# A change to a kernel

A Trainium2 kernel in Tile. Each change is traced through the code before it is run; then its result is given, and at the end why.

## The inputs

From the reference program:

~~~python
kernel_name = 'mk_macaron_d4_jaxref_r8_278f67'
~~~

The reference program's inputs, by name, type and shape:

~~~text
L0_attn_x: float32 [1, 2048, 128]
L0_attn_Wq: float32 [128, 1024]
L0_attn_Wk: float32 [128, 256]
L0_attn_Wv: float32 [128, 256]
L0_attn_Wconv: float32 [1536, 4]
L0_attn_Wa: float32 [128, 16]
L0_attn_Walpha: float32 [128, 16]
L0_attn_Wb: float32 [128, 4]
L0_attn_A_log: float32 [16]
L0_attn_dt_bias: float32 [16]
L0_attn_norm_w: float32 [64]
L0_attn_Wo: float32 [1024, 128]
L0_ffn_router_w: float32 [8, 128]
L0_ffn_router_b: float32 [8]
L0_ffn_expert_w: float32 [8, 128, 128]
L0_ffn_expert_b: float32 [8, 128]
L1_attn_W_in: float32 [128, 384]
L1_attn_b_in: float32 [384]
L1_attn_W_out: float32 [128, 128]
L1_attn_b_out: float32 [128]
L1_ffn_rw1: float32 [128, 128]
L1_ffn_rb1: float32 [128]
L1_ffn_rw2: float32 [128, 8]
L1_ffn_rb2: float32 [8]
L1_ffn_we1: float32 [8, 128, 512]
L1_ffn_be1: float32 [8, 512]
L1_ffn_we2: float32 [8, 512, 128]
L1_ffn_be2: float32 [8, 128]
L2_attn_guidance_trajectories: float32 [64, 128]
L2_ffn_router_gate: float32 [8, 128]
L2_ffn_w_gate: float32 [8, 512, 128]
L2_ffn_router_up: float32 [8, 128]
L2_ffn_w_up: float32 [8, 512, 128]
L2_ffn_router_down: float32 [8, 512]
L2_ffn_w_down: float32 [8, 128, 512]
L3_attn_a: float32 [128]
L3_attn_b: float32 [128]
L3_attn_w_out: float32 [128, 128]
L3_attn_b_out: float32 [128]
L3_ffn_router_w: float32 [128, 16]
L3_ffn_wg_r: float32 [16, 128, 32]
L3_ffn_wu_r: float32 [16, 128, 32]
L3_ffn_wd_r: float32 [16, 32, 128]
L3_ffn_wg_s: float32 [2, 128, 64]
L3_ffn_wu_s: float32 [2, 128, 64]
L3_ffn_wd_s: float32 [2, 64, 128]
~~~

## The kernel

This version passes the check below. Parts that the changes do not touch are left out, as marked.

~~~python
from contextlib import ExitStack
import numpy as np
import concourse.bass as bass
import concourse.tile as tile
from concourse import bass_utils, mybir
from concourse._compat import with_exitstack
F32 = mybir.dt.float32
BF16 = mybir.dt.bfloat16
AF = mybir.ActivationFunctionType
ALU = mybir.AluOpType
AX = mybir.AxisListType
PSUM = bass.MemoryType.PSUM
DRAM = bass.MemoryType.DRAM
P = 128
T = 2048
NT = T // P
BLK = 512
NB = T // BLK
# ... lines 19 to 22 left out
class Net:
    def __init__(self, ctx, tc, ins):
        self.tc, self.nc, self.ins = tc, tc.nc, ins
        nc = self.nc
        self.cpool = ctx.enter_context(tc.tile_pool(name="const", bufs=1))
        self.x = self.keep("x", [P, T])
        for b in range(NB):
            nc.sync.dma_start(self.x[:, blk(b)], ins["xT"][:, blk(b)])
        c = self.load("c128", [P, C_END])
        self.vec = self.load("vec", [P, V_END])
        self.row = self.keep("row", [P, R_END])
        nc.sync.dma_start(self.row, ins["row"].partition_broadcast(P))
        self.ident = c[:, C_ID : C_ID + P]
        self.upto = c[:, C_M : C_M + P]
        self.band = c[:, C_PT : C_PT + 3 * P].rearrange("p (k s) -> p k s", k=3)
        self.sela = c[:, C_SA : C_SA + 64].rearrange("p (i r) -> p i r", i=2)
        self.rev = {8: c[:, C_R8 : C_R8 + 8], 16: c[:, C_R16 : C_R16 + 16]}
        self.ident_bf = self.half("ident_bf", self.ident)
        with self.tc.tile_pool(name="sel", bufs=1) as pool:
            for name in ("sel8", "sel16"):
                sel = self.load(name, list(_SHAPES[name]), pool, tag="sel")
                setattr(self, name, self.half(f"{name}_bf", sel, P))
        self.avg = self.keep("avg", [P, P])
        nc.vector.memset(self.avg, 1.0 / P)
        self.center = self.keep("center", [P, P])
        self.quarter = self.keep("quarter", [P, 4, P])
        nc.gpsimd.memset(self.quarter, 0.0)
        for i in range(4):
            nc.gpsimd.memset(self.quarter[32 * i : 32 * i + 1, i, :], 1.0)
        nc.vector.tensor_tensor(self.center, self.ident, self.avg, ALU.subtract)
        self.eps = self.keep("eps", [P, 2])
        nc.vector.memset(self.eps[:, 0:1], 1e-5)
        nc.vector.memset(self.eps[:, 1:2], 1e-6)
    def keep(self, name, shape):
        return self.cpool.tile(shape, F32, tag=name, name=name)
    def half(self, name, src, rows=None, pool=None):
# ... lines 59 to 64 left out
    def load(self, name, shape, pool=None, tag=None):
        t = (pool or self.cpool).tile(shape, F32, tag=tag or name, name=name)
        self.nc.sync.dma_start(t, self.ins[name])
        return t
    def col(self, at):
        return self.vec[:, at : at + 1]
    def layernorm(self, pool):
        nc, tc = self.nc, self.tc
        xn = pool.tile([P, T], F32, tag="xn", name="xn")
        with tc.tile_pool(name="ln_s", bufs=2) as sp, tc.tile_pool(
# ... lines 75 to 96 left out
    def norm(self, sp, bank, b, xn=None, temp=None, wait=1):
# ... lines 98 to 129 left out
    def first_of_max(self, sp, l, E, k, oh=None):
# ... lines 131 to 143 left out
    def weights(self, sp, l, E, mode):
# ... lines 145 to 152 left out
        if mode != "top1":
# ... lines 154 to 156 left out
            _, oh2 = self.first_of_max(sp, l2, E, 2)
# ... lines 158 to 177 left out
    def rows_in_parts(self, sp, bank, cmb, rows):
# ... lines 179 to 193 left out
        ct = rows(3 * n, BF16)
# ... lines 195 to 197 left out
    def rows_stored(self, bank, cmb, ct, dp):
# ... lines 199 to 205 left out
        d = dp.tile([16, BLK], F32, tag="ct", name="rt_cd", bufs=4)[0:n]
# ... lines 207 to 209 left out
    def logits(self, sp, bank, src, w, E, bias=None):
# ... lines 211 to 218 left out
        if bias is None:
# ... lines 220 to 240 left out
        except StopIteration as end:
            return end.value
def blk(b):
    return slice(b * BLK, (b + 1) * BLK)
def tok(b, i):
    return slice(b * BLK + i * P, b * BLK + (i + 1) * P)
# ... lines 247 to 254 stand in the diff
        self.kp = ctx.enter_context(net.tc.tile_pool(name="f_r", bufs=1))
        self.dp = ctx.enter_context(net.tc.tile_pool(name="f_d", bufs=1, space=DRAM))
        self.kept, self.turn = {}, {}
    def rows(self, n, dtype):
        if n not in self.kept:
            count = 2 if dtype == BF16 else 1
            self.kept[n] = [
                self.kp.tile([P, BLK], dtype, tag=f"ct{n}{k}", name=f"f_ct{n}{k}") for k in range(count)
            ]
            for t in self.kept[n]:
                self.net.nc.gpsimd.memset(t, 0.0)
            self.turn[n] = 0
        self.turn[n] += 1
        return self.kept[n][self.turn[n] % len(self.kept[n])]
    def temp(self, name):
        return self.sp.tile([P, BLK], F32, tag="t", name=name, bufs=self.temps)
    def work(self, name):
        if not self.works:
            return self.temp(name)
        return self.sp.tile([P, BLK], F32, tag="j", name=name, bufs=self.works)
# ... lines 275 to 281 stand in the diff
        return self.pp.tile([P, BLK], F32, tag="y", name=name, bufs=1)
    def bank(self, name):
        return self.pp.tile([P, BLK], F32, tag="sm", name=name, bufs=self.small)
    def bank2(self, name):
        return self.pp.tile([P, 2 * BLK], BF16, tag="sm", name=name, bufs=self.small)
    def norm(self, b, xn=None, temp=None, wait=1):
        return self.net.norm(self.sp, self.bank, b, xn, temp, wait)
    def logits(self, src, w, E, bias=None):
        return self.net.logits(self.sp, self.bank, src, w, E, bias)
    def router(self, l, E, mode, rows=None):
        cmb = yield from self.net.weights(self.sp, l, E, mode)
        return (yield from self.net.rows_in_parts(self.sp, self.bank2, cmb, rows or self.rows))
    def stored(self, l, E, mode):
        cmb = yield from self.net.weights(self.sp, l, E, mode)
        return (yield from self.net.rows_stored(self.bank, cmb, self.work("f_cf"), self.dp))
    def fetch(self, place, d, first):
        rows = d[first : first + 4].rearrange("e t -> (e t)")
        self.net.nc.sync.dma_start(place.rearrange("p e t -> p (e t)"), rows.partition_broadcast(P))
        return place
    def spread(self, sel, ct):
        cb = self.pp.tile([P, BLK], F32, tag="cb", name="cb", bufs=4 - self.small)
        self.net.nc.tensor.matmul(cb, lhsT=sel, rhs=ct, start=True, stop=True)
        return cb
    def run(self, steps):
        steps[0].head()
        for step, after in zip(steps, steps[1:] + [None]):
            if after is not None:
                after.head()
            step.body()
class Step:
    def __init__(self, head, body):
        made = []
        self.head = lambda: made.append(whole(head()))
        self.body = lambda: whole(body(made[0]))
class Weave:
    def __init__(self, slack, beside):
        self.slack, self.beside = slack, beside
        self.clock, self.active, self.waiting = 0, [], []
        self.done, self.made, self.late = set(), {}, None
        self.requests = []
    def job(self, name, after, parts, slack=None):
        self.waiting.append((name, set(after), parts, slack))
    def request(self, name, after, may, bring):
        self.requests.append((name, after, may, bring))
    def start(self, name, parts, slack):
        self.active.append([self.clock, name, parts(), slack])
    def step(self, job):
        try:
            job[0] = self.clock + next(job[2]) + (self.slack if job[3] is None else job[3])
        except StopIteration as end:
            self.made[job[1]] = end.value
            self.done.add(job[1])
            self.active.remove(job)
    def pump(self):
        for each in list(self.waiting):
            count = sum(job[3] is None for job in self.active)
            if each[1] <= self.done and (each[3] is not None or count < self.beside):
                self.waiting.remove(each)
                self.start(each[0], *each[2:])
        for job in list(self.active):
            if self.clock >= job[0]:
                self.step(job)
        while self.requests and self.requests[0][1] in self.done and self.requests[0][2]():
            name, _, _, bring = self.requests.pop(0)
            bring()
            self.done.add(name)
    def finish(self, needs):
        while not needs <= self.done:
            mine = [job for job in self.active if job[1] in needs]
            if mine:
                self.step(mine[0])
                continue
            mine = [each for each in self.waiting if each[0] in needs]
# ... lines 355 to 357 left out
            elif self.late is not None:
# ... lines 359 to 367 left out
    def end_late(self):
        (name, parts), self.late = self.late, None
        whole(parts)
        self.done.add(name)
    def run(self, bodies):
        for name, needs, body in bodies:
            if self.late is not None and self.late[0][0] != name[0]:
                self.end_late()
            self.finish(set(needs))
            parts, count = body(), 0
            for more in parts:
                self.clock += 1
                count += 1
                if more == "late":
                    self.late = name, parts
                    break
                if count == 2 and self.late is not None:
                    self.end_late()
                self.pump()
            else:
                self.done.add(name)
        if self.late is not None:
            self.end_late()
# ... lines 391 to 409 left out
def gated_attention(net, w):
    nc, tc = net.nc, net.tc
    with ExitStack() as ctx:
        kp = ctx.enter_context(tc.tile_pool(name="ga_k", bufs=1))
        xn = net.layernorm(kp)
        pp = ctx.enter_context(tc.tile_pool(name="ga_p", bufs=2, space=PSUM))
        def half(name, src, rows=None):
            return net.half(f"ga_{name}", src, rows, kp)
        with tc.tile_pool(name="ga_c", bufs=1) as cp:
# ... lines 419 to 422 left out
        sp = ctx.enter_context(tc.tile_pool(name="ga_s", bufs=2))
# ... lines 424 to 435 left out
        for each in diags:
            for d in each:
                nc.gpsimd.memset(d.rearrange("p b c d -> p (b c d)"), 0.0)
        def temp(name):
# ... lines 440 to 442 left out
        def rows_of(parts, n, name):
# ... lines 444 to 447 left out
        def small(tag, n):
# ... lines 449 to 522 left out
        def prepare(b, out):
# ... lines 524 to 553 left out
            rows = sp.tile([12, BLK], BF16, tag="krows", name="ga_krows", bufs=1)
# ... lines 555 to 572 left out
        def chunk(b, i, p, made):
# ... lines 574 to 623 left out
            if not last:
# ... lines 625 to 642 left out
                st = state[:, p]
# ... lines 644 to 703 left out
        def output(b, made):
# ... lines 705 to 753 left out
        for _ in prepare(0, made[0]):
            pass
        for b in range(NB):
# ... lines 757 to 760 left out
            active = []
            while todo or active:
                if todo and len(active) < 4:
                    active.append(todo.pop(0))
                active = [s for s in active if next(s, active) is not active]
                next(beside, None)
                next(beside, None)
            for _ in beside:
                pass
        for _ in output(NB - 1, made[NB - 1]):
            pass
def moe_silu(net, fl, w):
    nc = net.nc
    def routed(xn, router):
        r_ps = fl.bank("f1_r_ps")
        nc.tensor.matmul(r_ps, lhsT=w["rw1"], rhs=xn, start=True, stop=True)
        r1 = fl.work("f1_r1")
# ... lines 778 to 780 left out
        l = yield from fl.logits(src, w["rw2"], 8, net.row[:, R_RB2 : R_RB2 + 8])
        return (yield from router(l, 8, "top2"))
    def body(b, xn, weights):
# ... lines 784 to 807 left out
        spread, biases = weights()
# ... lines 809 to 822 left out
        t = fl.temp("f1_t")
# ... lines 824 to 826 left out
def silu_steps(net, fl, w, more):
    routed, products = moe_silu(net, fl, w)
    def head(b):
        xn = yield from fl.norm(b)
        return xn, (yield from routed(xn, fl.router))
    def body(b, made):
        xn, ct = made
        spread = lambda e: fl.spread(net.sel8[:, e, :], ct)
        beside = more.get(b, iter(()))
        for _ in products(b, xn, lambda: (spread, lambda y: net.biases(y, w["be2"], ct, True))):
            next(beside, None)
            yield
        for _ in beside:
            pass
    return [Step(lambda b=b: head(b), lambda made, b=b: body(b, made)) for b in range(NB)]
class Slots:
    HT, TILES = 2 * BLK // P, 2 * 2 * BLK // P + 7
    def __init__(self, net, w, ctx):
        nc, tc = net.nc, net.tc
        self.net, self.w = net, w
        kp = self.kp = ctx.enter_context(tc.tile_pool(name="s_k", bufs=1))
        dp = self.dp = ctx.enter_context(tc.tile_pool(name="s_d", bufs=1, space=DRAM))
        keep = lambda name, shape, dtype=F32: kp.tile(shape, dtype, tag=name, name=f"s_{name}")
        n, m = self.HT, self.TILES
        w["be2f"] = keep("be2f", [8, P])
        nc.sync.dma_start(w["be2f"], net.ins["be2"][0:8])
        self.run = keep("run", [P, 8, n])
        nc.vector.memset(self.run, 1.0)
        nc.vector.memset(self.run[:, :, 0:1], 0.0)
        one = keep("one", [P, 24])
        nc.vector.memset(one, 1.0)
        self.one = one
        self.number = keep("number", [P, 24])
        nc.vector.tensor_tensor_scan(self.number, one, one, -1.0, ALU.mult, ALU.add)
        self.full = keep("full", [P, 8])
        nc.vector.tensor_scalar(self.full, self.number[:, 0:8], float(P), None, ALU.mult)
        self.oh = [keep(f"oh{k}", [P, 2, n, 8]) for k in range(2)]
        self.cmb = [keep(f"cmb{k}", [P, n, 8]) for k in range(2)]
        self.share = [keep(f"share{k}", [P, 2, n]) for k in range(2)]
# ... lines 866 to 871 stand in the diff
            nc.sync.dma_start(
                d.rearrange("(s r) d -> s (r d)", s=m).rearrange("s (k c) -> s k c", c=BLK),
                zeros.unsqueeze(1).to_broadcast([m, P * P // BLK, BLK]),
            )
        self.rows_of = {}
    def route(self, b, sp, bank, temp, held):
        nc, net, w = self.net.nc, self.net, self.w
        k, at = b // 2, slice(4 * (b % 2), 4 * (b % 2) + 4)
        xn = yield from net.norm(sp, bank, b, temp("s_xn"), temp, 3)
# ... lines 881 to 884 left out
        r = temp("s_r")
# ... lines 886 to 889 left out
        xt = self.rows_of[b] = held("s_xt")
# ... lines 891 to 893 left out
        l = yield from net.logits(sp, bank, src, w["rw2"], 8, net.row[:, R_RB2 : R_RB2 + 8])
# ... lines 895 to 898 left out
        mx, _ = net.first_of_max(sp, l, 8, 1, oh1)
# ... lines 900 to 921 left out
    def sort(self, k, bank, temp):
        nc, net, n = self.net.nc, self.net, self.HT
        oh = self.oh[k]
        space = temp("s_sort")
        m, total, before = (space[:, i * n * 8 : (i + 1) * n * 8] for i in range(3))
# ... lines 927 to 930 left out
        tiles = lambda a: a.rearrange("p (t e) -> p t e", e=8)
# ... lines 932 to 940 left out
        nc.vector.tensor_tensor_scan(
            before, self.run.rearrange("p e t -> p (e t)"), total, 0.0, ALU.mult, ALU.add
# ... lines 943 to 963 left out
        slot = self.slot[k]
        nc.vector.tensor_copy(slot, place.rearrange("p j t -> p (j t)"))
        for t in range(n):
            rows = self.rows_of[2 * k + t // 4][:, t % 4 * P : (t % 4 + 1) * P]
            for j in range(2):
                at = slot[:, j * n + t : j * n + t + 1]
                nc.gpsimd.indirect_dma_start(self.xd[k], bass.IndirectOffsetOnAxis(at, 0), rows, None)
# ... lines 971 to 979 left out
    def load(self, k, fl):
        nc = self.net.nc
        places = [fl.mid("s_x") for _ in range(2)]
        places = [p[:, i, :] for p in places for i in range(4)]
        for at, tiles in zip(places, self.groups()):
            n = len(tiles) * P
            nc.sync.dma_start(
                at[:, 0:n].rearrange("p (s d) -> p s d", d=P),
                self.xd[k][tiles[0] * P : tiles[0] * P + n].rearrange("(s p) d -> p s d", p=P),
            )
        return places
        yield
    def body(self, k, behind):
        nc, net, fl, w = self.net.nc, self.net, behind.fl, self.w
        if k == 0:
            behind.free -= 3
            self.wide = [fl.wide("s_w") for _ in range(3)]
        xs = behind.weave.made["loaded", 0, k]
        groups = self.groups()
        weights = lambda s: self.wide[s // 2 % 2][:, s % 2 * 2 : s % 2 * 2 + 2, :].rearrange("p a b -> p (a b)")
        biases, turned, sums = {}, {}, {}
        def fetch(s):
# ... lines 1002 to 1005 left out
            nc.vector.tensor_copy(weights(s), src)
# ... lines 1007 to 1009 left out
        def turn(g):
# ... lines 1011 to 1016 left out
            turned[g] = fl.temp("s_xf")
            nc.scalar.copy(turned[g][:, 0:n], ps[:, 0:n])
        def first(s):
            ps = fl.h("s_h_ps")
            x = turned[s // 4][:, s % 4 * P : (s % 4 + 1) * P]
            for c in range(4):
                at = slice(c * P, (c + 1) * P)
                nc.tensor.matmul(ps[:, at], lhsT=weights(s)[:, at], rhs=x, start=True, stop=True)
# ... lines 1025 to 1028 left out
        def second(s):
# ... lines 1030 to 1034 left out
            for c in range(4):
                at = slice(c * P, (c + 1) * P)
                nc.tensor.matmul(
                    y, lhsT=h[:, at], rhs=weights(s)[:, 512 + c * P : 512 + (c + 1) * P], start=c == 0, stop=c == 3
                )
            if s == groups[g][-1]:
                n = len(groups[g]) * P
                ys = fl.temp("s_ys")
# ... lines 1043 to 1060 left out
        if k:
            behind.free += 3
    def combine(self, b, fl):
        nc, net, n = self.net.nc, self.net, self.HT
        k, first = b // 2, 4 * (b % 2)
        got = [fl.work(f"s_g{j}") for j in range(2)]
# ... lines 1067 to 1075 left out
        ct = fl.work("s_ct")[0:8]
# ... lines 1077 to 1089 left out
        yield 2
        xb = net.x[:, blk(b)]
        nc.vector.tensor_tensor(xb, ps, xb, ALU.add)
        yield 1
class FullAttention:
    K, KS = 72, 75
    BETWEEN = 16
# ... lines 1097 to 1103 stand in the diff
        self.qd = [dp.tile([4, 3, 32, BLK], BF16, name=f"fa_qd{b}") for b in range(NB)]
        self.kd = [dp.tile([3, P, BLK], BF16, name=f"fa_kd{b}") for b in range(NB)]
        self.dd = slots.dp.tile([NB, 16, BLK], F32, tag="dd", name="fa_dd")
        self.dr = slots.dp.tile([NB, 16, BLK], F32, tag="dr", name="fa_dr")
        self.one = kp.tile([3, BLK], BF16, tag="one", name="fa_one")
        nc.gpsimd.memset(self.one, 1.0)
        self.zero = kp.tile([3, BLK], BF16, tag="zero", name="fa_zero")
        nc.gpsimd.memset(self.zero, 0.0)
        w.update(Weights(net, kp, ["wqk", "wv1"]))
        o = kp.tile([P, NB - 1, BLK], F32, tag="o", name="fa_o")
        self.heads_of = [o[:, b, :] for b in range(NB - 1)]
        self.heads_of.append(slots.kp.tile([P, BLK], F32, tag="o3", name="fa_o3"))
        self.xn = kp.tile([P, T], F32, tag="xn", name="fa_xn")
        self.stacks, self.values_of, self.shifted, self.max_of = {}, {}, {}, {}
        self.late, self.late_max = [], None
        self.tiles = self.first_pass()
    def narrow(self, name):
        return self.pp.tile([P, BLK], F32, tag=self.tag, name=name, bufs=self.banks)
    def project(self, b, bank, sp, temp):
        nc, net, w = self.net.nc, self.net, self.w
# ... lines 1124 to 1127 left out
        def split(f, name):
            parts = sp.tile([P, 3, BLK], BF16, tag="fa_parts", name=name)
            split3(nc, parts, f, temp("fa_f_r"))
# ... lines 1131 to 1135 left out
        f = temp("fa_f")
# ... lines 1137 to 1144 left out
        f = temp("fa_f")
# ... lines 1146 to 1152 left out
    def in_front(self, fl):
        self.pp, self.tag, self.banks = fl.pp, "sm", 2
        self.first_values = self.values(0)
        def all_of(b):
            yield from self.project(b, fl.h, fl.sp, fl.temp)
            next(self.first_values)
            yield
        def beside():
            yield from fl.norm(2, self.xn[:, blk(2)])
            yield from all_of(2)
            for _ in range(48):
                next(self.tiles)
                yield
        steps = [
            Step(lambda b=b: fl.norm(b, self.xn[:, blk(b)]), lambda _, b=b: all_of(b)) for b in range(2)
        ]
        return steps, beside()
    def load_keys(self, g, b):
        nc = self.net.nc
        if b == 0:
            ks = self.ep.tile([self.KS, NB, 4, BLK], BF16, tag="ks", name="fa_ks")
            self.stacks[g] = ks
            nc.sync.dma_start(
                ks[self.K : self.KS].rearrange("p b h t -> p (b h) t"),
                self.one.unsqueeze(1).to_broadcast([3, 4 * NB, BLK]),
            )
        ks = self.stacks[g]
        for j in range(3):
            rows = self.kd[b][j, 32 * g : 32 * g + 32].rearrange("(f h) t -> f (h t)", h=4)
            nc.sync.dma_start(
                ks[24 * j : 24 * j + 24, b].rearrange("p h t -> p (h t)"),
                rows.unsqueeze(0).to_broadcast([3, 8, 4 * BLK]),
            )
    def load_queries(self, g, b):
        nc, K = self.net.nc, self.K
        qs = self.ep.tile([self.KS, 4, BLK], BF16, tag="qs", name="fa_qs", bufs=5)
        self.shifted[g, b] = qs
        rows = self.qd[b][g].rearrange("i (f h) t -> (i f) (h t)", h=4)
        nc.sync.dma_start(
            qs[0:K].rearrange("p h t -> p (h t)"), rows.unsqueeze(0).to_broadcast([3, 24, 4 * BLK])
        )
        nc.sync.dma_start(qs[K : self.KS], self.zero.unsqueeze(1).to_broadcast([3, 4, BLK]))
    def values(self, g):
        nc, net = self.net.nc, self.net
        v = self.ep.tile([P, NT, P], F32, tag="v", name="fa_v")
        self.values_of[g] = v
        for b in range(NB):
            ps = self.narrow("fa_v_ps").rearrange("p (i c) -> p i c", i=4)
            for i in range(4):
                nc.tensor.matmul(
                    ps[:, i, :],
                    lhsT=self.xn[:, tok(b, i)],
                    rhs=self.w["wv1"][:, g, :],
                    start=True,
                    stop=True,
                )
            bv = net.row[:, R_BV + g * P : R_BV + (g + 1) * P]
            nc.vector.tensor_tensor(
                v[:, 4 * b : 4 * b + 4, :], ps, bv.unsqueeze(1).to_broadcast([P, 4, P]), ALU.add
            )
            yield
    def tile(self, u, k):
        nc = self.net.nc
        g, b = self.units[u]
        if k == 0:
            self.max_of[u] = self.ep.tile([P, 4, 4, NB], F32, tag="mx", name="fa_mx", bufs=3)
        mx, qs, ks = self.max_of[u], self.shifted[g, b], self.stacks[g]
        c, h, i = k // 16, k // 4 % 4, k % 4
        s1 = self.narrow("fa_s1")
        nc.tensor.matmul(
            s1, lhsT=qs[:, h, i * P : (i + 1) * P], rhs=ks[:, c, h, :], start=True, stop=True
        )
        nc.vector.tensor_reduce(mx[:, h, i, c : c + 1], s1, AX.X, ALU.max)
        if k == 63:
            nm = self.ep.tile([P, 16], F32, tag="nm", name="fa_nm")
            nc.vector.tensor_reduce(
                nm, self.max_of.pop(u).rearrange("p h i c -> p (h i) c"), AX.X, ALU.max, negate=True
            )
            self.late_max = self.shift(qs, nm)
    def shift(self, qs, nm):
        nc, K = self.net.nc, self.K
        ps = self.narrow("fa_m_ps")[0:16, 0:P]
# ... lines 1235 to 1243 left out
    def first_pass(self):
        units, split = self.units, self.BETWEEN
        order = [(0, k) for k in range(48)] + [(1, k) for k in range(split)]
        order += [(0, k) for k in range(48, 64)] + [(1, k) for k in range(split, 64)]
        order += [(u, k) for u in range(2, len(units)) for k in range(64)]
        since, more = 0, iter(())
        for u, k in order:
            self.tile(u, k)
            since += 1
            if k == 63:
# ... lines 1254 to 1267 stand in the diff
            yield
        for _ in self.late_max:
            pass
    def weighted(self, g, b):
        nc = self.net.nc
        ks, qs, v = self.stacks[g], self.shifted.pop((g, b)), self.values_of[g]
# ... lines 1274 to 1280 left out
        for n in range(NT):
            exs = []
            for half in range(2):
# ... lines 1284 to 1296 left out
                exs.append(ex)
            yield 1
            self.flush()
            self.late.append(lambda n=n, exs=exs: sums(n, exs))
        def gather():
            avs = self.temp("fa_avs")
# ... lines 1303 to 1308 left out
        self.late.append(gather)
    def flush(self):
        for each in self.late:
            each()
        self.late.clear()
    def temp(self, name):
        return self.sp.tile([P, BLK], F32, tag="t", name=name, bufs=4)
    def output(self, b, sp, bank, temp):
        nc, net = self.net.nc, self.net
# ... lines 1318 to 1329 stand in the diff
        nc.tensor.matmul(y, lhsT=self.w["wout1"], rhs=den, start=True, stop=True)
        yield 2
        xb = net.x[:, blk(b)]
        nc.vector.scalar_tensor_tensor(xb, y, net.col(V_BO), xb, ALU.add, ALU.add)
        yield 1
    def run(self):
        tc = self.net.tc
        with ExitStack() as ctx:
            self.sp = ctx.enter_context(tc.tile_pool(name="fa_s", bufs=2))
            self.pp = ctx.enter_context(tc.tile_pool(name="fa_p", bufs=1, space=PSUM))
            self.tag, self.banks = "n", 3
            with tc.manual_schedule(engines={mybir.EngineType.PE, mybir.EngineType.DVE}):
                def last_block():
                    b = NB - 1
                    yield from self.net.norm(self.sp, self.narrow, b, self.xn[:, blk(b)])
                    yield from self.project(b, self.narrow, self.sp, self.temp)
                for tiles in last_block():
                    for _ in range(tiles):
                        next(self.tiles)
                next(self.first_values)
                while self.late_max is None:
# ... lines 1351 to 1386 stand in the diff
        self.last = kp.tile([P, 1], F32, tag="last", name="g_last")
        self.before = kp.tile([P, P + 1], F32, tag="before", name="g_before")
        self.scanned = kp.tile([P, 1], F32, tag="scanned", name="ss_last")
        self.mids, self.halves, self.weighed = {}, {}, {}
        self.free = 4
        self.places = None
    def constants(self):
        nc, net, gt = self.net.nc, self.net, self.w["gt"]
        gsq = self.fl.work("g_gsq")[0:64, 0:P]
# ... lines 1396 to 1409 left out
    def norm(self, b, xn=None):
        fl = self.fl
        if xn is None:
            xn = fl.sp.tile([P, BLK], F32, tag="xn", name="ln_xn", bufs=3)
        return fl.norm(b, xn, fl.work, 3)
    def run(self):
        fl = self.fl
        weave = self.weave = Weave(2, 2)
        order = [("slots", 0, k) for k in range(2)]
# ... lines 1419 to 1422 left out
        order += [("glu", 0, 0), ("down", 1, 3)] + [("glu", 0, b) for b in range(1, NB)]
        order += [("glu", 1, b) for b in range(NB)]
        self.in_slots(weave)
# ... lines 1426 to 1429 left out
        keep = [each for each in order if each[0] not in ("down", "slots") and each[:2] != ("glu", 1)]
        bodies = []
        for b in range(NB):
            norm = lambda b=b: self.norm(b, self.fl.work("ln_xt"))
            weave.job(("scanned", 0, b), [("glu", 0, b)], norm)
            after = [("scanned", 0, b), "constants"] + ([("scan", 0, b - 1)] if b else [])
            weave.job(("scan", 0, b), after, lambda b=b: self.scan(b))
        for name in order:
            kind, k, b = name
            after = keep[: max(keep.index(name) - 2, 0)][-1:] if name in keep else []
            if kind == "slots":
                bodies.append((name, [("loaded", 0, b)], lambda k=b: self.slots.body(k, self)))
            elif kind == "in":
                after = after + rests[kind, k](b)
                weave.job(("head", k, b), after, lambda b=b: self.in_head(b))
                for what, first in (("gate", 0), ("up", 8)):
                    self.request(what, name, ("head", k, b), first)
                    weave.job((what, k, b), [(what, "all", k, b)], lambda a=(what, k, b): self.scale(*a), 0)
                bodies.append((name, [("gate", k, b)], lambda k=k, b=b: self.inner(k, b)))
            elif kind == "down":
                weave.job(("turn", k, b), [("in", k, b)], lambda k=k, b=b: self.down_head(k, b))
                self.request("mid", name, ("turn", k, b), 0)
                weave.job(("mid", k, b), [("mid", "half", k, b)], lambda k=k, b=b: self.lead(k, b), 0)
                bodies.append((name, [("mid", k, b), ("mid", "all", k, b)], lambda k=k, b=b: self.down(k, b)))
                if k == 0:
                    after = [name, "constants"] + ([("guided", 0, b - 1)] if b else [])
                    weave.job(("guided", 0, b), after, lambda b=b: self.guided(b))
            else:
                after = after + rests[kind, k](b)
                after += [("down", 1, 3)] if k else [("down", 1, 2)] if b > 1 else []
                weave.job(("last", k, b), after, lambda k=k, b=b: self.glu_input(k, b))
                weave.job(("routed", k, b), [("last", k, b)], lambda k=k, b=b: self.glu_head(k, b))
                bodies.append((name, [("last", k, b)], lambda k=k, b=b: self.glu(k, b)))
        ET = mybir.EngineType
        with self.net.tc.manual_schedule(engines={ET.PE, ET.DVE, ET.Activation}):
            weave.run(bodies)
    def request(self, what, name, after, first):
        _, k, b = name
        place = self.halves[what, k, b] = []
        def bring(half):
            d = self.weave.made[after][1]
            place.append(self.fl.fetch(self.fl.wide("f2_xs"), d, first + 4 * half))
            self.free -= 1
        for half in range(2):
            self.weave.request(
                (what, ("half", "all")[half], k, b), after, lambda: self.free > 0, lambda h=half: bring(h)
            )
    def in_slots(self, weave):
# ... lines 1478 to 1489 stand in the diff
    def in_head(self, b):
        fl = self.fl
        xn = yield from self.norm(b)
        l = yield from fl.logits(lambda i: xn[:, i * P : (i + 1) * P], self.w["rgu2"], 8)
        ct, d = yield from fl.stored(l, 8, "top2")
        return xn, d
    def scale(self, what, k, b):
        yield 10
        xn = self.weave.made["head", k, b][0]
# ... lines 1499 to 1502 left out
    def inner(self, k, b):
        nc, fl, w, weave = self.net.nc, self.fl, self.w, self.weave
        mid = self.mids[k, b] = fl.mid("f2_mid")
        for what, wt in (("gate", w["wg2"]), ("up", w["wu2"])):
            weave.finish({(what, k, b)})
            halves = self.halves.pop((what, k, b))
            for c in range(4):
# ... lines 1510 to 1520 left out
                if what == "gate":
                    nc.scalar.activation(mid[:, c, :], ps, AF.Silu)
                else:
                    nc.vector.tensor_tensor(mid[:, c, :], mid[:, c, :], ps, ALU.mult)
# ... lines 1525 to 1527 left out
    def down_head(self, k, b):
        nc, net, fl, mid = self.net.nc, self.net, self.fl, self.mids[k, b]
        ps = fl.bank("f2_lt_ps")
        for c in range(4):
            nc.tensor.matmul(
                ps[32 * c : 32 * c + 32], lhsT=self.w["rd2"][:, c, :], rhs=mid[:, c, :], start=True, stop=True
            )
        lt = fl.work("f2_lt")
# ... lines 1536 to 1546 left out
        return (yield from fl.stored(l, 8, "top2"))
    def scaled(self, k, b):
        mid, halves = self.mids[k, b], self.halves["mid", k, b]
        for e in range(8):
            for c in range(4):
                ms = self.fl.temp("f2_ms")
                self.net.nc.vector.tensor_tensor(ms, mid[:, c, :], halves[e // 4][:, e % 4, :], ALU.mult)
                yield e, c, ms
    def lead(self, k, b):
        yield 10
        ahead = self.weighed[k, b] = self.scaled(k, b)
        return [next(ahead) for _ in range(3)]
    def down(self, k, b):
        nc, fl = self.net.nc, self.fl
        y = fl.y("f2_y")
        queue, ahead = self.weave.made["mid", k, b], self.weighed.pop((k, b))
        while queue:
            more = next(ahead, None)
            if more is not None:
                queue.append(more)
            e, c, ms = queue.pop(0)
            nc.tensor.matmul(
                y,
                lhsT=self.w["wd2"][:, c, e, :],
# ... lines 1571 to 1578 left out
        self.mids.pop((k, b))
        self.net.add_to_x(b, y, 0.5)
        yield
    def guided(self, b):
        nc, net, fl, gt, last = self.net.nc, self.net, self.fl, self.w["gt"], self.last
        by_tile = lambda a: a.rearrange("p (i d) -> p i d", i=4)
        small = lambda tag: fl.sp.tile([P, 4], F32, tag=f"g_{tag}", name=f"g_{tag}", bufs=1)
        def length(out, src):
            sq = fl.work("g_sq")
# ... lines 1588 to 1606 left out
        mag, an, valid, rv, rs, mw = (small(k) for k in ("mag", "an", "valid", "rv", "rs", "mw"))
        dn = fl.work("g_dn")
        nc.scalar.copy(dn, ps)
        yield 1
        yield from length(mag, dn)
# ... lines 1612 to 1619 left out
        yield from length(an, dn)
# ... lines 1621 to 1632 left out
        m, r = small("m"), small("r")
# ... lines 1634 to 1644 left out
        wt = fl.work("g_wt")[0:64]
# ... lines 1646 to 1653 left out
        t = by_tile(fl.work("g_t"))
# ... lines 1655 to 1660 left out
        tr = by_tile(fl.work("g_tr"))
# ... lines 1662 to 1693 left out
    def glu_input(self, k, b):
        if (k, b) == (1, 0):
            self.inputs = self.fl.mid("f3_xn")
        return (yield from self.norm(b, self.inputs[:, b, :] if k else None))
    def glu_head(self, k, b):
        fl, xn = self.fl, self.weave.made["last", k, b]
        l = yield from fl.logits(lambda i: xn[:, i * P : (i + 1) * P], self.w["rw3"], 16)
        def rows(n, _):
# ... lines 1702 to 1708 stand in the diff
    def glu(self, k, b):
        nc, net, fl, w = self.net.nc, self.net, self.fl, self.w
        xn = self.weave.made["last", k, b]
        self.weave.beside, self.weave.slack = 3, 0
        y = fl.y("f3_y")
        queue = []
        def second():
            c, h = queue.pop(0)
            nc.tensor.matmul(y, lhsT=w["wd3"][:, c, :], rhs=h, start=c == 4, stop=c == 3)
        for c in (4, 0, 1, 2, 3):
            at = slice(c * P, (c + 1) * P)
            g_ps = fl.h("f3_g")
            nc.tensor.matmul(g_ps, lhsT=w["wg3"][:, at], rhs=xn, start=True, stop=True)
            h = fl.temp("f3_h")
# ... lines 1723 to 1725 left out
            nc.tensor.matmul(u_ps, lhsT=w["wu3"][:, at], rhs=xn, start=True, stop=True)
            if c == 0:
                self.weave.finish({("routed", k, b)})
            if c < 4:
                cb = fl.spread(net.sel16[:, c, :], self.weave.made["routed", k, b])
# ... lines 1731 to 1734 left out
            queue.append((c, h))
# ... lines 1736 to 1738 left out
        yield "late"
# ... lines 1740 to 1745 left out
    def scan(self, b):
        nc, net, fl, xn = self.net.nc, self.net, self.fl, self.weave.made["scanned", 0, b]
        bx = fl.work("ss_bx")
        nc.vector.tensor_scalar(bx, xn, net.col(V_B), None, ALU.mult)
        y = fl.work("ss_y")
# ... lines 1751 to 1755 left out
        nc.tensor.matmul(o, lhsT=self.w["wout3"], rhs=y, start=True, stop=True)
# ... lines 1757 to 1759 left out
_SHAPES = {
# ... lines 1761 to 1765 left out
    "rgu2": (P, 16), "rd2": (P, 4, 32), "wg2": (P, 8, 512), "wu2": (P, 8, 512), "wd2": (P, 4, 8, P),
    "gt": (64, P),
    "rw3": (P, 16), "wg3": (P, 640), "wu3": (P, 640), "wd3": (P, 5, P), "wout3": (P, P),
}
class Weights(dict):
    def __init__(self, net, pool, names):
        super().__init__()
        self.net, self.pool = net, pool
        for name in names:
            self[name] = net.load(name, list(_SHAPES[name]), pool)
    def parts(self, names):
        with self.net.tc.tile_pool(name="w_parts", bufs=2) as pool:
            for name in names:
                rows, n = _SHAPES[name]
                src = self.net.load(name, [rows, n], pool, tag="src")
                rest = pool.tile([rows, n], F32, tag="rest", name=f"{name}_r")
                self[name] = self.pool.tile([P, 3, n], BF16, tag=name, name=f"{name}_3")
                self.net.nc.gpsimd.memset(self[name], 0.0)
                split3(self.net.nc, self[name][0:rows], src, rest)
@with_exitstack
def macaron_kernel(ctx: ExitStack, tc: tile.TileContext, ins, out):
    nc = tc.nc
    net = Net(ctx, tc, ins)
    w = Weights(net, net.cpool, ["rw0"])
    w.parts(["eb0", "be2"])
    with tc.tile_pool(name="w_l0", bufs=1) as wp:
        w.update(Weights(net, wp, ["w0", "wz", "wq", "wk", "wv", "wo"]))
        with ExitStack() as c:
            fl = Flow(net, c, 1)
            fl.run(moe_top1(net, fl, w))
        gated_attention(net, w)
    small = ctx.enter_context(tc.tile_pool(name="w_small", bufs=1))
    w.update(Weights(net, small, ["rw1", "rw2", "we"]))
    w.update(Weights(net, small, ["wout1", "rgu2", "rd2", "gt"]))
    slots = Slots(net, w, ctx)
    with ExitStack() as outer:
        fa = FullAttention(net, w, outer, slots)
        with ExitStack() as c:
            w.update(Weights(net, c.enter_context(tc.tile_pool(name="w_f0", bufs=1)), ["w0"]))
            fl = Flow(net, c, 2)
            p, beside = fa.in_front(fl)
# ... lines 1807 to 1816 stand in the diff
    c = np.zeros((P, C_END), f)
    c[:, C_ID : C_ID + P] = np.eye(P)
    c[:, C_M : C_M + P] = i[:, None] <= i[None, :]
    for k, (first, shift) in enumerate(((True, 0), (False, 0), (False, P))):
        d, s = i[:, None] - 1 - shift, i[None, :]
        n = np.minimum(s, 8) if first else np.full_like(s, 8)
# ... lines 1823 to 1827 left out
        at = C_SA + 32 * k
# ... lines 1829 to 1848 left out
def _layout(t):
    a = {}
    a["xT"] = t["L0_attn_x"][0].T
    a.update(_constants())
# ... lines 1853 to 1880 left out
    a["wg2"] = t["L2_ffn_w_gate"].transpose(2, 0, 1)
    a["wu2"] = t["L2_ffn_w_up"].transpose(2, 0, 1)
    a["wd2"] = t["L2_ffn_w_down"].transpose(2, 0, 1).reshape(4, P, 8, P).transpose(1, 0, 2, 3)
    a["gt"] = t["L2_attn_guidance_trajectories"]
    a["rw3"] = t["L3_ffn_router_w"]
# ... lines 1886 to 1888 left out
    a["wg3"] = both("L3_ffn_wg_r", "L3_ffn_wg_s")
    a["wu3"] = both("L3_ffn_wu_r", "L3_ffn_wu_s")
    a["wd3"] = np.concatenate(
        [t["L3_ffn_wd_r"].reshape(4, P, P), t["L3_ffn_wd_s"].reshape(1, P, P)]
    ).transpose(1, 0, 2)
    a["wout3"] = t["L3_attn_w_out"].T
# ... lines 1895 to 1916 left out
def kernel(**inputs):
    import concourse.bacc as _bacc
    from concourse.bass_utils import run_bass_kernel_spmd as _run
# ... lines 1920 to 1934 left out
~~~

## The check

Each version is built for the chip and then run in the instruction-level simulator with its race detector on. The run must end, and the outputs must be finite and agree with the reference within bounds. A version can fail by a data race, a semaphore race, a deadlock, NaN or inf, wrong values, a read of memory that it has not written, or a refusal by the build. The simulator fills memory that was never written with NaN and refuses most reads of bytes that still belong to an earlier tile. Tile gives a tile its slot at its first write; tiles of one tag take their slots in the order in which the code first writes them, while other ready work may be reordered; a deadlock over slots is found when the kernel is built.

## Change 1, to the kernel above

~~~diff
--- before.py
+++ after.py
@@ -247,8 +247,8 @@
 def over(a, n):
     return a.unsqueeze(2).to_broadcast([a.shape[0], a.shape[1], n])
 class Flow:
-    def __init__(self, net, ctx, large, temps=5, works=0, small=2):
-        self.net, self.temps, self.works, self.small = net, temps, works, small
+    def __init__(self, net, ctx, large, temps=5, works=0, small=2, mids=None):
+        self.net, self.temps, self.works, self.small, self.mids = net, temps, works, small, mids
         self.sp = ctx.enter_context(net.tc.tile_pool(name="f_s", bufs=small))
         self.pp = ctx.enter_context(net.tc.tile_pool(name="f_p", bufs=2, space=PSUM))
         self.large = large
@@ -275,7 +275,7 @@
     def wide(self, name):
         return self.sp.tile([P, 4, BLK], F32, tag="wide", name=name, bufs=self.large)
     def mid(self, name):
-        return self.sp.tile([P, 4, BLK], F32, tag="mid", name=name, bufs=2)
+        return self.mids.tile([P, 4, BLK], F32, tag="mid", name=name)
     def h(self, name):
         return self.pp.tile([P, BLK], F32, tag="h", name=name, bufs=3)
     def y(self, name):
@@ -866,6 +866,7 @@
         self.slot = [keep(f"slot{k}", [P, 2 * n], mybir.dt.uint32) for k in range(2)]
         self.expert = [keep(f"expert{k}", [P, 24], mybir.dt.uint32) for k in range(2)]
         self.xd = [dp.tile([m * P, P], F32, tag=f"x{k}", name=f"s_xd{k}") for k in range(2)]
+        self.rd = dp.tile([P, BLK], F32, tag="rows", name="s_rd")
         self.yd = [dp.tile([m * P, P], F32, tag=f"y{k}", name=f"s_yd{k}") for k in range(2)]
         zeros = net.quarter[1 : 1 + m].rearrange("p i t -> p (i t)")
         for d in self.xd:
@@ -1097,7 +1098,9 @@
     def __init__(self, net, w, ctx, slots):
         nc, tc = net.nc, net.tc
         self.net, self.w, self.slots = net, w, slots
-        self.units = [(g, b) for g in range(4) for b in range(NB)]
+        self.units = [(g, b) for g in range(2) for b in range(NB)]
+        self.units += [(2, 0), (2, 1), (3, 0), (3, 1), (2, 2), (3, 2), (2, 3), (3, 3)]
+        self.fresh = [u for u in range(15) if self.units[u + 1][0] > max(g for g, _ in self.units[: u + 1])]
         dp = ctx.enter_context(tc.tile_pool(name="fa_d", bufs=1, space=DRAM))
         self.kp = kp = ctx.enter_context(tc.tile_pool(name="fa_k", bufs=1))
         self.ep = ctx.enter_context(tc.tile_pool(name="fa_e", bufs=2))
@@ -1254,14 +1257,14 @@
                 since = 0
             if since in (3, 6) and self.late_max is not None:
                 next(self.late_max)
-            if u > 0 and units[u][1] == NB - 1 and units[u][0] < 3:
+            if u in self.fresh:
                 if k == 0:
-                    more = self.values(units[u][0] + 1)
-                if k % 16 == 14:
+                    more = self.values(units[u + 1][0])
+                if k in (40, 46, 52, 58):
                     next(more)
             if u > 0 and k in (24, 28, 32, 36) and u + 1 < len(units):
                 g, b = units[u + 1]
-                if b == 0:
+                if u in self.fresh:
                     self.load_keys(g, (k - 24) // 4)
                 if k == 24:
                     self.load_queries(g, b)
@@ -1318,12 +1321,12 @@
         dense = lambda d: d[b].rearrange("h (c t) -> (h c) t", t=64)
         rc = sp.tile([P, 64], F32, tag="rc", name="fa_rc", bufs=1)
         nc.sync.dma_start(rc, dense(self.dd))
-        yield 8
+        yield 6
         nc.vector.reciprocal(rc, rc)
         nc.sync.dma_start(dense(self.dr), rc)
         den = temp("fa_den")
         nc.sync.dma_start(den, self.dr[b].unsqueeze(1).to_broadcast([16, 8, BLK]))
-        yield 8
+        yield 6
         nc.vector.tensor_tensor(den, self.heads_of[b], den, ALU.mult)
         yield 1
         y = bank("fa_y")
@@ -1351,36 +1354,39 @@
                     next(self.tiles)
                 for _ in range(14):
                     next(self.tiles)
-                clock, active = 0, []
+                clock, active, ended = 0, [], None
                 for g, b in self.units:
                     for step, tiles in enumerate(self.weighted(g, b)):
                         for _ in range(tiles):
                             next(self.tiles, None)
                         clock += 1
-                        if g == 3 and b and step == 4:
-                            active.append([clock, self.behind(b - 1)])
+                        if ended is not None and step == 4:
+                            active.append([clock, self.behind(ended)])
                         for each in list(active):
                             if clock >= each[0]:
                                 more = next(each[1], None)
                                 if more is None:
                                     active.remove(each)
                                 else:
-                                    each[0] = clock + more
+                                    each[0] = clock + more + 1
+                    ended = b if g == 3 else None
                 self.flush()
                 for _, each in active:
                     whole(each)
     def behind(self, b):
         yield from self.output(b, self.sp, self.narrow, self.temp)
-        if b < 2:
-            temp = lambda name: self.sp.tile([P, BLK], F32, tag="st", name=name, bufs=3)
-            yield from self.slots.route(b, self.sp, self.narrow, temp, temp)
+        temp = lambda name: self.sp.tile([P, BLK], F32, tag="st", name=name, bufs=2)
+        held = lambda name: self.sp.tile([P, BLK], F32, tag="sx", name=name, bufs=2)
+        yield from self.slots.route(b, self.sp, self.narrow, temp, held)
+        if b == 2:
+            self.net.nc.sync.dma_start(self.slots.rd, self.slots.rows_of[b])
         if b == 1:
             yield from self.slots.sort(0, self.narrow, self.temp)
 class Behind:
-    def __init__(self, net, fl, w, ctx, out, slots, fa):
+    def __init__(self, net, fl, w, ctx, out, slots, fa, late):
         nc = net.nc
         self.net, self.fl, self.w, self.out = net, fl, w, out
-        self.slots, self.fa = slots, fa
+        self.slots, self.fa, self.late = slots, fa, late
         kp = self.kp = ctx.enter_context(net.tc.tile_pool(name="f_k", bufs=1))
         self.gut = kp.tile([P, 64], F32, tag="gut", name="g_gut")
         self.rate = kp.tile([P, 1], F32, tag="ah", name="ss_ah")
@@ -1478,12 +1484,25 @@
         fl, slots = self.fl, self.slots
         held = lambda name: fl.sp.tile([P, BLK], F32, tag="xn", name=name, bufs=3)
         weave.job(("loaded", 0, 0), [], lambda: slots.load(0, fl))
-        weave.job(("route", 0, 2), [], lambda: slots.route(2, fl.sp, fl.bank, fl.work, held))
-        weave.job("output", [], lambda: self.fa.output(NB - 1, fl.sp, fl.bank, fl.work))
-        weave.job(("route", 0, 3), ["output"], lambda: slots.route(3, fl.sp, fl.bank, fl.work, held))
-        weave.job(("sort", 0, 1), [("route", 0, 2), ("route", 0, 3)], lambda: slots.sort(1, fl.bank, fl.work))
+        weave.job("output", [("loaded", 0, 0)], lambda: self.fa.output(NB - 1, fl.sp, fl.bank, fl.work), 0)
+        def rows():
+            rows = slots.rows_of[2] = held("s_xt")
+            self.net.nc.sync.dma_start(rows, slots.rd)
+            return rows
+            yield
+        def load(*names):
+            self.w.update(Weights(self.net, self.late, names))
+            return
+            yield
+        weave.job("rows", ["output"], rows, 0)
+        weave.job("wg2", ["output"], lambda: load("wg2"), 0)
+        route = lambda: slots.route(3, fl.sp, fl.bank, fl.work, held)
+        weave.job(("route", 0, 3), ["output"], route, 0)
+        sort = lambda: slots.sort(1, fl.bank, fl.work)
+        weave.job(("sort", 0, 1), ["rows", ("route", 0, 3)], sort, 0)
+        weave.job(("loaded", 0, 1), [("sort", 0, 1)], lambda: slots.load(1, fl), 0)
+        weave.job("weights", [("loaded", 0, 1)], lambda: load("wu2", "wd2", "rw3", "wg3", "wu3", "wd3", "wout3"), 0)
         weave.job("constants", [("sort", 0, 1)], self.constants)
-        weave.job(("loaded", 0, 1), [("sort", 0, 1)], lambda: slots.load(1, fl))
         for b in range(NB):
             after = [("slots", 0, b // 2)] + ([("sort", 0, 1)] if b < 2 else [])
             weave.job(("combined", 0, b), after, lambda b=b: slots.combine(b, fl))
@@ -1702,7 +1721,7 @@
             if (k, b) < (0, 2):
                 return fl.rows(n, BF16)
             if self.places is None:
-                self.places = fl.sp.tile([P, 8, BLK], BF16, tag="mid", name="f3_ct", bufs=2)
+                self.places = fl.mids.tile([P, 8, BLK], BF16, tag="mid", name="f3_ct")
                 self.net.nc.gpsimd.memset(self.places, 0.0)
             return self.places[:, 4 * k + b, :]
         return (yield from fl.router(l, 16, "top2p", rows))
@@ -1807,10 +1826,10 @@
             a = silu_steps(net, fl, w, {NB - 1: beside})
             fl.run(moe_top1(net, fl, w) + [a[0], a[1], p[0], p[1], a[2], a[3]])
         fa.run()
-    late = ctx.enter_context(tc.tile_pool(name="w_late", bufs=1))
-    w.update(Weights(net, late, ["wg2", "wu2", "wd2", "rw3", "wg3", "wu3", "wd3", "wout3"]))
     with ExitStack() as c:
-        Behind(net, Flow(net, c, 4, 5, 6, 3), w, c, out, slots, fa).run()
+        mids = c.enter_context(tc.tile_pool(name="f_m", bufs=2))
+        late = c.enter_context(tc.tile_pool(name="w_late", bufs=1))
+        Behind(net, Flow(net, c, 4, 5, 6, 3, mids), w, c, out, slots, fa, late).run()
 def _constants():
     f = np.float32
     i = np.arange(P)
~~~

### Trace

1. The diff, hunk by hunk.
   - `Flow` takes `mids`, and `mid()` draws tag "mid" from that pool.
   - `Slots` gains DRAM tile `s_rd` [128,512] F32.
   - `units` is reordered, and `fresh` replaces the group-boundary test.
   - In `first_pass`, `values` moves to k 40/46/52/58, and keys load when `u in self.fresh`.
   - In `output`, the waits drop from 8 to 6.
   - In `FullAttention.run`, `behind` starts via `ended`, with one extra clock per yield.
   - In `behind`, "st" falls from 3 to 2 buffers, a new "sx" tag has 2, block 2 is routed too, and its rows are stored to `rd`.
   - In `in_slots`, there are new jobs `rows`, `wg2` and `weights`, and `route 2` is removed.
   - `places` comes from `mids`.
   - The top level opens pools `f_m` and `w_late` before `Flow` and passes `late`.

2. Unit order. The list is (0,0..3) at 0–3, (1,0..3) at 4–7, then 8 (2,0), 9 (2,1), 10 (3,0), 11 (3,1), 12 (2,2), 13 (3,2), 14 (2,3), 15 (3,3). `fresh` wants `units[u+1][0]` above every earlier group. u=3 gives 1>0, u=7 gives 2>1, u=9 gives 3>2. At u=11 the next group is 2, which is not above 3. So `fresh`=[3,7,9], and each of groups 1–3 gets keys and values exactly once. Group 0 is loaded elsewhere, as before.

3. Do the key slots hold? `ks` is in `fa_e` with two buffers. Group 2 takes the slot of group 0, group 3 that of group 1. Group 1 is last read by `weighted` of unit 7.
   - The lead of the first pass: 48 + 16 + 16 = 80 tiles until `late_max` is set at (0,63), then `range(14)`, so 94 when `weighted` of unit 0 starts.
   - Some yields of `weighted` are in left-out lines. About 64 tiles per unit is needed for the lead to stay level, because `weighted(u)` needs unit u's maxima.
   - On that count unit 7 ends near tile 94+8·64=606. Keys for group 3 are requested at u=9, k=24, tile 600, slightly earlier. They are DMAs on SP, and SP is not in `manual_schedule(engines={PE, DVE})`, so the first write waits for the slot while PE goes on. The first PE read of the new `ks` is tile 640. PE has passed unit 7 before it, so there is no cycle.

4. Do the value slots hold? This write is on DVE, whose order is manual, so an early write could block. `values(3)` is a generator: `self.ep.tile(... tag="v")` and its first `tensor_tensor` run at the first `next`, u=9, k=40, tile 616. The old occupant, group 1's `v`, is last read by `sums(15)` of unit 7, kept in `self.late` and flushed by `self.flush()` during n=0 of unit 8, around tile 610. That is before 616. The former k=14 would have been tile 590 and too early, which explains the move. The four nexts finish at k=58, before unit 10 is weighted. The margin is about six tiles and rests partly on unprinted yields.

5. Is `heads_of[b]` complete when `output(b)` reads it? Group 3 of every b comes last: (2,b) always precedes (3,b).
   - `ended` is 0 after unit 10, so `behind(0)` starts in unit 11 at step 4; `behind(1)` in unit 12; after unit 12 `ended` is None; `behind(2)` in unit 14; block 3 is left for the `output` job.
   - `gather` of the ended unit is flushed in the next unit's first trips. This is the same step-4 offset as before, with the tracked dependency on `dd` behind it.
   - The shorter `yield 6` only changes instruction placement; the DMA to `rc` and the reciprocal remain ordered by Tile.

6. Are two "st" buffers enough for `route`? Before, all of `xn`, temporaries, `r` and `xt` shared three, and block 0's `s_xt` stayed held until `sort(0)`. So route(1) ran with two free slots that also had to hold its own `s_xt`. Now two slots serve the same temporaries without `s_xt`. That suspicion closes. The starts of `behind(0)` and `behind(1)` are one unit apart, as before.

7. "sx" has two slots and three users. Block 2's `s_xt` needs block 0's slot, whose last readers are the indirect DMAs in `sort(0, ...)`. That sort follows route(1) in `behind(1)`, started two units before `behind(2)`. `behind(2)` must first run its own output and norm. For a cycle, `behind(1)` would have to lag by more than two units plus that prefix. If anything remains after the loop, `for _, each in active: whole(each)` runs the older first. No cycle shows.

8. Store and reload of block 2's rows: `dma_start(self.slots.rd, self.slots.rows_of[b])` writes all of [128,512] F32. `rows()` later replaces `rows_of[2]` with a fresh "xn" tile filled from `rd`. A DMA reading what another wrote needs the first one's completion semaphore, as the Trainium skill states under DMA ordering; `rd` is a Tile-tracked tile, so Tile supplies that wait. `sort(1)` requires both "rows" and ("route",0,3), so the closed `fa_s` tile is not read. Route 2's one-hots and shares live in `Slots.kp`, open to the end.

9. Are the late weights present when named? `inner` evaluates `w["wg2"]` and `w["wu2"]` while it is traced. Body ("slots",0,1) first needs ("loaded",0,1). Job "weights" has slack 0, so `each[3] is not None` starts it at the next `pump`, and with `return` before `yield` it ends on its first step. The slots body pumps many times before any "in" body. "wg2" follows "output", a transitive need of ("loaded",0,1), and starts likewise. `self.w` is the same dictionary that `update` fills.

10. Mid tiles: four `s_x` tiles over two slots. `load(1)` waits for `turn` reads of body 0, and body 0 reads nothing of `load(1)`. `places` [P,8,512] BF16 is 8192 bytes, equal to 4·512·4. `fl.mid` appears in the printed code only under `Behind` and its slots, where `mids` is given. Filling a pool after later pools open is already done with `slots.kp`.

11. Space. The behind stage moves "mid" without adding to it. The attention stage gains 2 KiB per partition (6 to 8). The total cannot be formed from printed lines, but growth is small. Lines defining `rests` are left out; no printed line still needs ("route",0,2).

12. Weighing. No certain fault appears. The riskiest access is the group 3 `v` write at tile 616 over group 1's slot, closed by the `self.flush()` after the first `yield 1` of unit 8. The remaining danger is a slot cycle or lack of space hidden in unprinted lines. The forecast is a pass.

Verdict before the run: it passes the check (chance of passing: 75 in 100).

### Result

The version passed the check. It also gave the right result on a Trainium2 chip.

## Why change 1 passed

A near version deadlocked:

~~~text
DeadlockException: Deadlock detected!
Tile fa_ks_10550 (needed by I-10551, InstDMACopy from kernel.py::1178) is waiting for a slot of tag 'ks' of pool 'fa_e' (bufs=2); all of that tag's slots are held by fa_ks_7826, fa_ks_9629.
Tile fa_qs_11464 (needed by I-11465, InstDMACopy from kernel.py::1194) is waiting for a slot of tag 'qs' of pool 'fa_e' (bufs=5); all of that tag's slots are held by fa_qs_10102, fa_qs_10555, fa_qs_11023, fa_qs_9181, fa_qs_9634.
Tile fa_v_10480 (needed by I-10486, InstTensorTensor from kernel.py::1213) is waiting for a slot of tag 'v' of pool 'fa_e' (bufs=2); all of that tag's slots are held by fa_v_7756, fa_v_9559.
[cut]
~~~

From that version to this one:

~~~diff
--- before.py
+++ after.py
@@ -1261,5 +1261,5 @@
                 if k == 0:
                     more = self.values(units[u + 1][0])
-                if k % 16 == 14:
+                if k in (40, 46, 52, 58):
                     next(more)
             if u > 0 and k in (24, 28, 32, 36) and u + 1 < len(units):
~~~

The tightest place is the value slot of group 3. `units` now puts (3,0) two units after (2,0), so `fresh` is [3,7,9] and `values(3)` runs in unit 9. Tag `v` has two slots, and group 3 must take that of group 1, last read by the sums flushed early in `weighted` of unit 8. DVE and PE are under `manual_schedule`, so a DVE write placed before those sums cannot be overtaken.

`k in (40, 46, 52, 58)` puts the first write at tile 9·64+40=616. With a lead of 94 tiles and about 64 per unit, unit 7 ends near 606 and its flush comes near 610.

The near version wrote at k=14, tile 590. Its message says `fa_v_10480` waits while `fa_v_7756` and `fa_v_9559` hold both slots. The gaps, 1803 and 921, fit four units and then two, so these are likely groups 3, 1 and 2. The blocked DVE write likely held back the reductions behind it, then the PE banks, then the sums that would free the slot. The waiting `ks` and `qs` fit the same stall.

The rule comes from the code and the message: under a manual engine order, a slot's new first write on a manually ordered engine must stand after its old readers where these depend on work behind that write.

The trace in hindsight. The forecast was right. Step 4 decided it: it placed the old first write at tile 590, the new one at 616 and the flush near 610, and called the former "too early"; the near version's message bears this out. The figure 610, and so the margin of six, rests on yields in left-out lines. The build settles the doubts about a slot cycle and about space in steps 7, 10 and 11.

To carry over. When units are reordered so that a tile group follows its predecessor sooner, recount for each slot tag whether the first write on a manually ordered engine still stands after the last reader of the slot's old tile, including readers put off to a later flush.
